# A change to a kernel

A Trainium2 kernel in raw Bass. Each change is traced through the code before it is run; then its result is given, and at the end why.

## The inputs

From the reference program:

~~~python
kernel_name = 'mk_conv_seq_d1_conv_nchw256_r4_849ad8'
_drawn_inputs = setup_inputs
def setup_inputs(seed: int=0):
    np.random.seed(seed)
    _w = jnp.asarray
    def _rec_inputs():
        import jax
        import jax.numpy as jnp
        _gk = jax.random.key(seed)
        x = -0.0003957 + 1 * jax.random.normal(jax.random.fold_in(_gk, 1), (16, 64, 56, 56), jnp.float32)
        return x
    x = _rec_inputs()
    def _L0_conv_setup():
        import jax, jax.numpy as jnp
        import numpy as np
        EPS = 1e-05
        CG_GROUPS = 4
        CG_ALPHA = 2.0
        def conv3x3(x, w, stride=1):
            return jax.lax.conv_general_dilated(x, w, window_strides=(stride, stride), padding=((1, 1), (1, 1)), dimension_numbers=('NCHW', 'OIHW', 'NCHW'))
        def qconv_cg(x, w, theta):
            cin = x.shape[1]
            base = cin // CG_GROUPS
            yp = conv3x3(x[:, :base], w[:, :base])
            yr = conv3x3(x[:, base:], w[:, base:])
            d = jax.nn.sigmoid(CG_ALPHA * (yp - theta[None, :, None, None]))
            return yp + d * yr
        def bn(x, gamma, beta, mean, var):
            inv = gamma * jax.lax.rsqrt(var + EPS)
            return x * inv[None, :, None, None] + (beta - mean * inv)[None, :, None, None]
        key = jax.random.key(seed)
        k0, k1, k2 = jax.random.split(key, 3)
        C = 64
        x = jax.random.normal(k0, (16, C, 56, 56), jnp.float32)
        scale = 1.0 / np.sqrt(C * 9)
        w_a = jax.random.normal(k1, (C, C, 3, 3), jnp.float32) * scale
        w_b = jax.random.normal(k2, (C, C, 3, 3), jnp.float32) * scale
        z = jnp.zeros((C,), jnp.float32)
        o = jnp.ones((C,), jnp.float32)
        return dict(x=x, w_a=w_a, theta_a=z, gamma_a=o, beta_a=z, mean_a=z, var_a=o, w_b=w_b, theta_b=z, gamma_b=o, beta_b=z, mean_b=z, var_b=o)
    _L0_conv_all = _L0_conv_setup()
    _L0_conv_in = {k: v for k, v in _L0_conv_all.items() if k in ('w_a', 'theta_a', 'gamma_a', 'beta_a', 'mean_a', 'var_a', 'w_b', 'theta_b', 'gamma_b', 'beta_b', 'mean_b', 'var_b')}
    del _L0_conv_all
    return {'x': x, 'L0_conv_w_a': _L0_conv_in['w_a'], 'L0_conv_theta_a': _L0_conv_in['theta_a'], 'L0_conv_gamma_a': _L0_conv_in['gamma_a'], 'L0_conv_beta_a': _L0_conv_in['beta_a'], 'L0_conv_mean_a': _L0_conv_in['mean_a'], 'L0_conv_var_a': _L0_conv_in['var_a'], 'L0_conv_w_b': _L0_conv_in['w_b'], 'L0_conv_theta_b': _L0_conv_in['theta_b'], 'L0_conv_gamma_b': _L0_conv_in['gamma_b'], 'L0_conv_beta_b': _L0_conv_in['beta_b'], 'L0_conv_mean_b': _L0_conv_in['mean_b'], 'L0_conv_var_b': _L0_conv_in['var_b']}
def setup_inputs(seed=0):
    import zlib
    import numpy as np
    out = dict(_drawn_inputs(seed))
    spreads = {'L0_conv_theta_a': (0.0, 0.428),
     'L0_conv_gamma_a': (1.0, 0.2),
     'L0_conv_beta_a': (0.0, 0.1),
     'L0_conv_mean_a': (0.0, 0.1),
     'L0_conv_var_a': (1.0, 0.2),
     'L0_conv_theta_b': (0.0, 0.352),
     'L0_conv_gamma_b': (1.0, 0.2),
     'L0_conv_beta_b': (0.0, 0.1),
     'L0_conv_mean_b': (0.0, 0.1),
     'L0_conv_var_b': (1.0, 0.2)}
    factors = {}
    for name, (base, spread) in spreads.items():
        noise = np.random.default_rng([zlib.crc32(name.encode()), seed]).standard_normal(out[name].shape)
        drawn = base * np.exp(spread * noise) if base else spread * noise
        out[name] = jnp.asarray(drawn.astype(out[name].dtype))
    for name, factor in factors.items():
        out[name] = (out[name] * factor).astype(out[name].dtype)
    return out
~~~

## The kernel

This version passes the check below. Parts that the changes do not touch are left out, as marked.

~~~python
from contextlib import ExitStack
import concourse.bass as bass
from concourse import mybir
ALU = mybir.AluOpType
ACT = mybir.ActivationFunctionType
F32 = mybir.dt.float32
F32R = mybir.dt.float32r
P = 128
EPS = 1e-5
ALPHA = 2.0
GROUPS = 4
TAPS = 3
BANK = 512
# ... lines 14 to 26 stand in the diff
    assert C == GROUPS * GR and GROUPS * ROWS == P and B % 2 == 0
    SLOTS = H // 2
    XS = SLOTS + 1
    PITCH = W + 1
    HALF = BLK // 2
# ... lines 32 to 39 stand in the diff
        second += [("b", 3 * img + r) for r in range(3)]
        if img == EDGE:
            second.append(("e", 0))
# ... lines 43 to 61 stand in the diff
        nb = len(order) - na
        ready = nb < len(second) and na >= a_needed(second[nb]) and place["a", a_needed(second[nb]) - 1] + MARGIN <= n
        blk = second[nb] if na == NA or ready and order[-1][0] == "a" else ("a", na)
# ... lines 65 to 83 stand in the diff
        if g == 0 or g == bank_groups(b)[0]:
# ... lines 85 to 104 stand in the diff
        def sem(name):
            return ctx.enter_context(nc.semaphore(name))
        x32 = sb("x32", [P, X_IMGS * XS, W])
        x_hi = sb("x_hi", [P, XH_IMGS, 1 + XS * PITCH + 1], F32R)
        x_lo = sb("x_lo", [P, XH_IMGS, 1 + XS * PITCH + 1], F32R)
        h_hi = sb("h_hi", [P, 1 + HRING * PITCH + 1], F32R)
        h_lo = sb("h_lo", [P, 1 + HRING * PITCH + 1], F32R)
        mix = sb("mix", [P, MIX, BLK_B * W])
        rows_out = sb("rows_out", [P, OUT_RING, BLK_B * W])
        EDGE_COLS = 1 + EDGE * PITCH + 1
        NAT, PAD = C * TAPS * TAPS, (TAPS + 1) * TAPS * C * 2
        early = sb("early", [P, 2 * (NAT + PAD)])
        w_nat = [early[0:C, k * NAT:(k + 1) * NAT].rearrange("o (i a b) -> o i a b", a=TAPS, b=TAPS)
                 for k in range(2)]
        w_pad = [early[0:C, 2 * NAT + k * PAD:2 * NAT + (k + 1) * PAD].rearrange(
            "o (r b i q) -> o r b i q", r=TAPS + 1, b=TAPS, q=2) for k in range(2)]
        e_hi = sb("e_hi", [P, 2, EDGE_COLS], F32R)
        e_lo = sb("e_lo", [P, 2, EDGE_COLS], F32R)
        x_edge = early[:, 0:EDGE * W]
        w_hi = [sb(f"w_hi{k}", [P, 2 * TAPS, P], F32R) for k in range(2)]
        w_lo = [sb(f"w_lo{k}", [P, 2 * TAPS, P], F32R) for k in range(2)]
        w_edge_hi = sb("w_edge_hi", [P, 2 * TAPS, P], F32R)
        w_edge_lo = sb("w_edge_lo", [P, 2 * TAPS, P], F32R)
        ident = sb("ident", [C, C])
        prm_rows = sb("prm_rows", [10, C])
        prm_dup = sb("prm_dup", [10, C, 2])
        prm = sb("prm", [P, 2, 5])
        veps = sb("veps", [P, 2])
        rvar = sb("rvar", [P, 2])
        rstd0 = sb("rstd0", [P, 2])
        sq = sb("sq", [P, 2])
        corr = sb("corr", [P, 2])
        rstd = sb("rstd", [P, 2])
        inv = sb("inv", [P, 2])
        mi = sb("mi", [P, 2])
        shift = sb("shift", [P, 2])
        gate_bias = sb("gate_bias", [P, 2])
        psum_flat = ctx.enter_context(nc.psum_tensor("acc", [P, 8 * BANK], F32))
        psum = psum_flat[:].rearrange("p (b n) -> p b n", n=BANK)
        w_landed = [sem(f"w_landed{c}") for c in "ab"]
        prm_landed = sem("prm_landed")
# ... lines 146 to 151 stand in the diff
        prmdup_ready = sem("prmdup_ready")
        prmT_ready = sem("prmT_ready")
        rvar_ready = sem("rvar_ready")
        rstd0_ready = sem("rstd0_ready")
        prm_chain = sem("prm_chain")
        consts_ready = sem("consts_ready")
# ... lines 158 to 164 stand in the diff
        visit_done = [sem(f"visit_done{g}") for g in range(GROUPS)]
        gate_ready = sem("gate_ready")
        gated_ready = sem("gated_ready")
        mixed_ready = sem("mixed_ready")
        h_ready = sem("h_ready")
        hhi_ready = sem("hhi_ready")
        hlo_ready = sem("hlo_ready")
        resid_ready = sem("resid_ready")
        out_ready = sem("out_ready")
        out_stored = [sem(f"out_stored{n}") for n in range(OUT_RING)]
        wedge_zero = sem("wedge_zero")
        wedge_ready = sem("wedge_ready")
        ecols_zero = sem("ecols_zero")
        edges_ready = sem("edges_ready")
        x_edge_landed = [sem(f"x_edge_landed{n}") for n in range(NE)]
        def slots(tile, t, k):
            return tile[:, 1 + t * PITCH:1 + (t + k) * PITCH].rearrange("p (s w) -> p s w", w=PITCH)
        def rows_of(bank, blk):
            first, k = bank * BANK, slots_of(blk)
            if leading(blk):
                at = psum_flat[:, first:first + k * PITCH]
            elif bank:
                at = psum_flat[:, first - 1:first - 1 + k * PITCH]
            else:
                return psum_flat[:, 0:k * PITCH].rearrange("p (s w) -> p s w", w=PITCH)[:, :, :W]
            return at.rearrange("p (s w) -> p s w", w=PITCH)[:, :, 1:]
        def yr_rows(b):
            return rows_of(b % YR_BANKS, order[b])
        def yp_rows(b):
            return rows_of(YR_BANKS + b % YP_BANKS, order[b])
        def mixed(b):
            return mix[:, b % MIX, 0:slots_of(order[b]) * W]
# ... lines 197 to 203 stand in the diff
                return slots(tile, t, k)[:, :, 1:1 + W]
# ... lines 205 to 224 stand in the diff
        def rows_at(tile, slot0, dram, img, q, s0, s1):
            if q == 0:
                lo, hi, back = max(s0, 1), s1, 1
            else:
                lo, hi, back = s0, min(s1, SLOTS), 0
            return tile[q:P:2, slot0 + lo:slot0 + hi, :], dram[img, 1 - q, :, lo - back:hi - back, :]
        def load_x(eng, img, s0, s1, done, parities=(0, 1)):
            for q in parities:
                to, src = rows_at(x32, (img % X_IMGS) * XS, x_rows, img, q, s0, s1)
                eng.dma_start(to, src).then_inc(done, 16)
        @block.sync
        def _(sp):
            def stored(m):
                return out_stored[m % OUT_RING]
            def store(m):
                kind, n = second[m]
                sp.wait_ge(out_ready, m + 1)
                if kind == "e":
                    for q, row in ((0, H - 1), (1, 0)):
                        sp.dma_start(out[n * EDGE:(n + 1) * EDGE, :, row].rearrange("b c w -> c b w"),
                                     rows_out[q:P:2, m % OUT_RING, 0:EDGE * W].rearrange("p (b w) -> p b w", w=W)
                                     ).then_inc(stored(m), 16)
                    return
                img, s0, k = b_slots(n)
                for q in range(2):
                    sp.dma_start(out_rows[img, 1 - q, :, s0 - 1 + q:s0 - 1 + q + k],
                                 rows_out[q:P:2, m % OUT_RING].rearrange("p (s w) -> p s w", w=W)
                                 ).then_inc(stored(m), 16)
            def load_x_edge(n):
                for q, row in ((0, H - 1), (1, 0)):
                    sp.dma_start(x_edge[q:P:2].rearrange("p (b w) -> p b w", w=W),
                                 x[n * EDGE:(n + 1) * EDGE, :, row].rearrange("b c w -> c b w")
                                 ).then_inc(x_edge_landed[n], 16)
# ... lines 258 to 271 stand in the diff
                    img = n // 3 - 1
                    sp.wait_ge(resid_ready, residual_done(img))
                    load_x(sp, img + X_IMGS, 0, XS, x_landed[img % X_IMGS])
                if kind == "b" and n == 3 * EDGE + 6:
                    sp.wait_ge(resid_ready, second_of["e", 0] + 1)
                    load_x_edge(1)
                store(m)
            for n in range(OUT_RING):
# ... lines 280 to 285 stand in the diff
                                    base=0, pattern=[[-1, C]], channel_multiplier=1
                                    ).then_inc(ident_ready, 1)
            rows = [theta_a, gamma_a, beta_a, mean_a, var_a, theta_b, gamma_b, beta_b, mean_b, var_b]
            for n, v in enumerate(rows):
# ... lines 290 to 295 stand in the diff
                nc.gpsimd.memset(t[:].bitcast(F32), 0.0).then_inc(wedge_zero, 1)
                pool.wait_ge(wedge_zero, n + 1)
                pool.wait_ge((whi_ready, wlo_ready)[n], 4)
                for c in range(2):
                    nc.gpsimd.tensor_copy(t[:, c * TAPS:(c + 1) * TAPS, c:P:2],
                                          (w_hi[1], w_lo[1])[n][:, c * TAPS:(c + 1) * TAPS, c:P:2]
                                          ).then_inc(wedge_ready, 1)
            for t in (e_hi, e_lo):
# ... lines 304 to 350 stand in the diff
                img, s, k = b_slots(n)
                at = back + ((img % H_IMGS) * SLOTS + s - 1 + c) * PITCH + dx
                return (h_hi, h_lo)[part][rows, at:at + k * PITCH - back]
# ... lines 354 to 363 stand in the diff
                kind3, tap = divmod(u, 2 * TAPS)
                part, w = ((0, hi), (0, lo), (1, hi))[kind3]
                c, dx = divmod(tap, TAPS)
                bank = YR_BANKS + b % YP_BANKS if g == 0 else b % YR_BANKS
                alone = g == 0
                return pe.matmul(sums(bank, blk), w[g * ROWS:(g + 1) * ROWS, tap],
# ... lines 370 to 387 stand in the diff
                        if kind == "a":
                            pe.wait_ge(xhi_ready, chunks_needed(n))
                            if n == 0:
                                pe.wait_ge(whi_ready, 1)
                        else:
                            pe.wait_ge(hhi_ready, a_needed((kind, n)))
                            if (kind, n) == ("b", 0):
                                pe.wait_ge(hpads_zero, 4)
                            if kind == "e":
                                pe.wait_ge(edges_ready, 2 * len(edge_sources) // NE * (n + 1))
# ... lines 398 to 404 stand in the diff
                    if u == 4 * TAPS and g == bank_groups(b)[0]:
                        if kind == "a":
                            pe.wait_ge(xlo_ready, chunks_needed(n))
                        else:
                            pe.wait_ge(hlo_ready, a_needed((kind, n)))
                    if u == 0 and group_before(g, b):
# ... lines 411 to 419 stand in the diff
                    if u == UNITS - 1:
# ... lines 421 to 457 stand in the diff
                k = 0 if kind == "a" else 1
                act.wait_ge(visit_done[0], visits(0, b))
                if b >= MIX:
                    was, m = order[b - MIX]
                    if was == "a":
                        act.wait_ge(hlo_ready, m + 1)
                    else:
                        act.wait_ge(resid_ready, second_of[was, m] + 1)
                nc.scalar.activation(mix_rows(b), yp_rows(b), ACT.Sigmoid, scale=ALPHA,
                                     bias=gate_bias[:, k:k + 1]).then_inc(gate_ready, 1)
            def finish(b):
                kind, n = order[b]
                if kind == "a":
                    act.wait_ge(mixed_ready, b + 1)
                    nc.scalar.activation(mixed(b), mixed(b), ACT.Relu, scale=inv[:, 0:1],
                                         bias=shift[:, 0:1]).then_inc(h_ready, 1)
                    if n == 0:
                        act.wait_ge(hpads_zero, 4)
                    act.wait_ge(h_ready, n + 1)
                    edges_kept(act, n)
                    nc.scalar.activation(in_middle(h_hi, n), as_block(mixed(b), n), ACT.Copy
                                         ).then_inc(hhi_ready, 1)
                    return
                m = second_of[kind, n]
                act.wait_ge(resid_ready, m + 1)
                rows = rows_out[:, m % OUT_RING, 0:slots_of(order[b]) * W]
# ... lines 484 to 502 stand in the diff
                pads = x32[:, lo * XS:hi * XS].rearrange("p (i s) w -> p i s w", s=XS)
                nc.vector.memset(pads[:, :, 0:XS:XS - 1, :], 0.0).then_inc(xpads_zero, 1)
            zero_x_pads(0, 1)
            zero_x_pads(1, X_IMGS)
            for t in (x_hi, x_lo):
                nc.vector.memset(t[:, :, 0].bitcast(F32), 0.0)
                last = nc.vector.memset(t[:, :, 1::PITCH].bitcast(F32), 0.0)
            last.then_inc(xcols_zero, 1)
            def weights_even(k):
# ... lines 512 to 527 stand in the diff
                ins.then_inc(prm_chain, 1)
# ... lines 529 to 535 stand in the diff
                link(nc.vector.tensor_scalar(veps[:], var, EPS, None, ALU.add))
                nc.vector.reciprocal(rvar[:], veps[:]).then_inc(rvar_ready, 1)
                dve.wait_ge(rstd0_ready, 1)
                link(nc.vector.tensor_tensor(sq[:], rstd0[:], rstd0[:], ALU.mult))
                link(nc.vector.tensor_tensor(corr[:], sq[:], veps[:], ALU.mult))
                link(nc.vector.tensor_scalar(corr[:], corr[:], -0.5, 1.5, ALU.mult, ALU.add))
                link(nc.vector.tensor_tensor(rstd[:], rstd0[:], corr[:], ALU.mult))
                link(nc.vector.tensor_tensor(inv[:], gamma, rstd[:], ALU.mult))
                link(nc.vector.tensor_tensor(mi[:], mean, inv[:], ALU.mult))
# ... lines 545 to 578 stand in the diff
                dve.wait_ge(mixed_ready, b + 1)
                if m >= OUT_RING:
                    dve.wait_ge(out_stored[m % OUT_RING], 32 * (m // OUT_RING))
                if kind == "e":
                    dve.wait_ge(x_edge_landed[n], 32)
                    was = x_edge[:, :]
                else:
                    img, s, k = b_slots(n)
                    t = (img % X_IMGS) * XS + s
                    was = x32[:, t:t + k, :].rearrange("p s w -> p (s w)")
                nc.vector.scalar_tensor_tensor(rows_out[:, m % OUT_RING, 0:slots_of(order[b]) * W], mixed(b),
# ... lines 590 to 615 stand in the diff
    import numpy as _np
    import concourse.bacc as _bacc
    from concourse import mybir as _mybir
    from concourse.bass_utils import run_bass_kernel_spmd as _run
    nc = _bacc.Bacc("TRN2", target_bir_lowering=False, num_devices=1)
    arrays, args = {}, []
    for name in _INS:
        a = _np.ascontiguousarray(inputs[name])
        arrays[f"in_{name}_dram"] = a
        args.append(nc.dram_tensor(f"in_{name}_dram", a.shape, _mybir.dt.from_np(a.dtype), kind="ExternalInput").ap())
    shape = inputs["x"].shape
    args.append(nc.dram_tensor("out_0_dram", shape, _mybir.dt.from_np(_np.dtype("float32")), kind="ExternalOutput").ap())
# ... lines 628 to 630 left out
~~~

## The check

Each version is built for the chip and then run in the instruction-level simulator with its race detector on. The run must end, and the outputs must be finite and agree with the reference within bounds. A version can fail by a data race, a semaphore race, a deadlock, NaN or inf, wrong values, a read of memory that it has not written, or a refusal by the build. The simulator fills memory that was never written with NaN and refuses most reads of bytes that still belong to an earlier tile. The race detector takes semaphore waits and drains, with what follows from them, as order. Queue order serves between TensorE's matmuls and transposes, except in the row-tile case below; on another engine it does not order a compute instruction's write after an earlier compute instruction's read, whatever the distance. It also counts as data races, when nothing orders them, two engines on one PSUM bank and 32-partition quadrant, reads included; two matmuls from different row tiles of one tiling mode into one bank and quadrant; and two Pool instructions in which different Q7 cores both read or both write the same 16 partitions, the cores being counted from each operand's start partition. A wait on an engine's compute instruction covers its earlier compute instructions. Most reads of SBUF or PSUM bytes last written under another tensor's name are refused, padding included.

## Change 1, to the kernel above

~~~diff
--- before.py
+++ after.py
@@ -14,13 +14,17 @@
 GR = 16
 ROWS = 2 * GR
 BLK, BLK_B = 8, 9
+SHORT, SHORT_PAIRS = 7, 2
 YR_BANKS, YP_BANKS = 5, 3
-TURNS = {4: ((0, 1, 2, 3), (0, 3, 2, 1), (1, 0, 3, 2), (2, 1, 0, 3)),
-         5: ((0, 1, 2, 3, 4), (0, 3, 1, 4, 2), (1, 0, 2, 3, 4), (2, 4, 0, 1, 3))}
+TURNS = ((0, 1, 2, 3), (0, 3, 2, 1), (1, 0, 3, 2), (2, 1, 0, 3))
+ROUND = len(TURNS)
 OFFSET = (20, 0, 6, 12)
+EARLY = 3
+WARM = 10
+W_BANK, W_STEPS = 4, (40, 50)
 XH_IMGS, X_IMGS, H_IMGS, MIX, OUT_RING = 4, 6, 4, 4, 4
 MARGIN = 8
-AHEAD, SOON = 6, 4
+AHEAD, SOON = 8, 4
 def gated_conv_pair_kernel(nc, x, w_a, theta_a, gamma_a, beta_a, mean_a, var_a,
                            w_b, theta_b, gamma_b, beta_b, mean_b, var_b, out):
     B, C, H, W = x.shape
@@ -32,8 +36,17 @@
     HRING = H_IMGS * SLOTS
     EDGE = BLK
     assert BLK_B * PITCH - 1 <= BANK and SLOTS == 3 * BLK + HALF == 3 * BLK_B + 1 and B % EDGE == 0
-    A_PAIR = 7
-    NA = B // 2 * A_PAIR
+    a_slots = []
+    for pair in range(B // 2):
+        size = SHORT if pair < SHORT_PAIRS else BLK
+        for img in (2 * pair, 2 * pair + 1):
+            a_slots += [[(img, t, size)] for t in range(0, SLOTS - size + 1, size)]
+        if SLOTS % size:
+            assert SLOTS % size == HALF
+            a_slots.append([(2 * pair, SLOTS - HALF, HALF), (2 * pair + 1, SLOTS - HALF, HALF)])
+    NA = len(a_slots)
+    a_of = {(img, t): n for n, parts in enumerate(a_slots) for img, first, k in parts
+            for t in range(first, first + k)}
     NB, NE = 3 * B, B // EDGE
     second = []
     for img in range(B):
@@ -43,19 +56,12 @@
     second[-4:] = [second[-3], second[-2], second[-4], second[-1], ("e", 1)]
     def b_slots(n):
         return n // 3, 1 + n % 3 * BLK_B, BLK_B
-    def a_slots(n):
-        pair, r = divmod(n, A_PAIR)
-        if r == A_PAIR - 1:
-            return [(2 * pair, 3 * BLK, HALF), (2 * pair + 1, 3 * BLK, HALF)]
-        return [(2 * pair + r // 3, r % 3 * BLK, BLK)]
-    def a_of(img, slot):
-        return img // 2 * A_PAIR + (A_PAIR - 1 if slot >= 3 * BLK else img % 2 * 3 + slot // BLK)
     def a_needed(blk):
         kind, n = blk
         if kind == "e":
-            return (n + 1) * EDGE // 2 * A_PAIR
+            return a_of[(n + 1) * EDGE - 1, SLOTS - 1] + 1
         img, s0, k = b_slots(n)
-        return max(a_of(img, s) for s in range(s0 - 1, s0 + k)) + 1
+        return max(a_of[img, t] for t in range(s0 - 1, s0 + k)) + 1
     order, place = [], {}
     for n in range(NA + len(second)):
         na = sum(kind == "a" for kind, m in order)
@@ -65,19 +71,13 @@
         place[blk] = n
         order.append(blk)
     TOTAL = len(order)
-    FIVES = TOTAL % 4
-    rounds = [(n, 4) for n in range(0, TOTAL - 5 * FIVES - 4, 4)]
-    rounds += [(TOTAL - 4 - 5 * n, 5) for n in range(FIVES, 0, -1)] + [(TOTAL - 4, 4)]
-    round_of = {first + n: (first, size) for first, size in rounds for n in range(size)}
-    assert sorted(round_of) == list(range(TOTAL))
+    assert TOTAL % ROUND == 0
     def turn(g, b):
-        first, size = round_of[b]
-        return TURNS[size][g].index(b - first)
+        return TURNS[g].index(b % ROUND)
     def visited(g, visit):
-        first, size = round_of[visit]
-        return first + TURNS[size][g][visit - first]
+        return visit // ROUND * ROUND + TURNS[g][visit % ROUND]
     def visits(g, b):
-        return round_of[b][0] + turn(g, b) + 1
+        return b // ROUND * ROUND + turn(g, b) + 1
     def bank_groups(b):
         return sorted(range(1, GROUPS), key=lambda g: turn(g, b) * 18 + OFFSET[g])
     def group_before(g, b):
@@ -85,20 +85,21 @@
             return None
         return bank_groups(b)[bank_groups(b).index(g) - 1]
     def slots_of(blk):
-        return BLK_B if blk[0] == "b" else BLK
+        kind, n = blk
+        return BLK_B if kind == "b" else EDGE if kind == "e" else sum(k for img, t, k in a_slots[n])
     def leading(blk):
-        return 0 if blk[0] == "b" else 1
+        return 1 - slots_of(blk) % 2
     second_of = {blk: n for n, blk in enumerate(second)}
     def residual_done(img):
         return second_of["b", 3 * img + 2] + 1
-    edge_sources = [n for n in range(NA) if n % A_PAIR in (0, 3, A_PAIR - 1)]
-    CHUNKS = ((0, BLK + 1), (BLK + 1, 2 * BLK + 1), (2 * BLK + 1, XS))
-    def chunk_of(n):
-        pair, r = divmod(n, A_PAIR)
-        return None if r == A_PAIR - 1 else (2 * pair + r // 3, r % 3)
+    edge_sources = [n for n, parts in enumerate(a_slots) if parts[0][1] == 0 or parts[0][1] + parts[0][2] == SLOTS]
+    chunks = []
+    for parts in a_slots:
+        img, t, k = parts[0]
+        last = XS if t + k + HALF >= SLOTS else t + k + 1
+        chunks.append((img, t + 1 if t else 0, last) if len(parts) == 1 else None)
     def chunks_needed(n):
-        pair, r = divmod(n, A_PAIR)
-        return 6 * pair + min(r + 1, 6)
+        return sum(c is not None for c in chunks[:n + 1])
     with ExitStack() as ctx:
         def sb(name, shape, dt=F32):
             return ctx.enter_context(nc.sbuf_tensor(name, shape, dt))
@@ -146,6 +147,8 @@
         ident_ready = sem("ident_ready")
         wpad_ready = sem("wpad_ready")
         wpad_odd_ready = sem("wpad_odd_ready")
+        zeros_ready = sem("zeros_ready")
+        warm_done = sem("warm_done")
         wt_ready = sem("wt_ready")
         whi_ready = sem("whi_ready")
         wlo_ready = sem("wlo_ready")
@@ -158,7 +161,7 @@
         xpads_zero = sem("xpads_zero")
         xcols_zero = sem("xcols_zero")
         hpads_zero = sem("hpads_zero")
-        x_first = sem("x_first")
+        x_first = [sem(f"x_first{n}") for n in range(2)]
         x_landed = [sem(f"x_landed{n}") for n in range(X_IMGS)]
         xhi_ready = sem("xhi_ready")
         xlo_ready = sem("xlo_ready")
@@ -197,7 +200,7 @@
         def mix_rows(b):
             return mixed(b).rearrange("p (s w) -> p s w", w=W)
         def in_middle(tile, n):
-            parts = a_slots(n)
+            parts = a_slots[n]
             img, s, k = parts[0]
             t = (img % H_IMGS) * SLOTS + s
             if len(parts) == 1:
@@ -205,20 +208,22 @@
             pair = slots(tile, (img % H_IMGS) * SLOTS, 2 * SLOTS).rearrange("p (i s) w -> p i s w", i=2)
             return pair[:, :, s:s + k, 1:1 + W]
         def as_block(tile, n):
-            if len(a_slots(n)) == 1:
+            if len(a_slots[n]) == 1:
                 return tile.rearrange("p (s w) -> p s w", w=W)
             return tile.rearrange("p (i s w) -> p i s w", i=2, w=W)
-        def x_chunk(img, c):
-            s0, s1 = CHUNKS[c]
+        def x_chunk(n):
+            img, s0, s1 = chunks[n]
             t = (img % X_IMGS) * XS
             return x32[:, t + s0:t + s1, :]
-        def split_chunk(tile, img, c):
-            s0, s1 = CHUNKS[c]
+        def split_chunk(tile, n):
+            img, s0, s1 = chunks[n]
             return slots(tile[:, img % XH_IMGS], s0, s1 - s0)[:, :, 1:1 + W]
         def edges_kept(eng, n):
-            before = [m for m in edge_sources if m <= n - H_IMGS // 2 * A_PAIR]
-            if n in edge_sources and before:
-                eng.wait_ge(edges_ready, 2 * len(before))
+            img, t, k = a_slots[n][0]
+            img += len(a_slots[n]) - 1
+            if n in edge_sources and img >= H_IMGS:
+                kept = a_of[img - H_IMGS, t if t == 0 else SLOTS - 1]
+                eng.wait_ge(edges_ready, 2 * (edge_sources.index(kept) + 1))
         block = ctx.enter_context(nc.Block())
         x_rows = x.rearrange("b c (s q) w -> b q c s w", q=2)
         out_rows = out.rearrange("b c (s q) w -> b q c s w", q=2)
@@ -258,14 +263,16 @@
             sp.dma_start(w_nat[0].rearrange("o i a b -> o (i a b)"),
                          w_a.rearrange("o i a b -> o (i a b)")).then_inc(w_landed[0], 16)
             sp.wait_ge(xpads_zero, 1)
-            load_x(sp, 0, 0, BLK + 1, x_first, (0,))
+            load_x(sp, 0, 0, SHORT + 1, x_first[0], (0,))
+            load_x(sp, 0, SHORT + 1, XS, x_landed[0])
+            sp.wait_ge(xpads_zero, 2)
+            load_x(sp, 1, 0, SHORT + 1, x_first[1])
             sp.dma_start(w_nat[1].rearrange("o i a b -> o (i a b)"),
                          w_b.rearrange("o i a b -> o (i a b)")).then_inc(w_landed[1], 16)
-            load_x(sp, 0, BLK + 1, XS, x_landed[0])
-            sp.wait_ge(xpads_zero, 2)
-            for img in range(1, X_IMGS):
+            load_x(sp, 1, SHORT + 1, XS, x_landed[1])
+            for img in range(2, X_IMGS):
                 load_x(sp, img, 0, XS, x_landed[img])
-            sp.wait_ge(wt_ready, 2)
+            sp.wait_ge(wt_ready, 4)
             load_x_edge(0)
             for m, (kind, n) in enumerate(second):
                 if kind == "b" and n % 3 == 0 and 0 < n and n // 3 - 1 + X_IMGS < B:
@@ -280,6 +287,7 @@
                 sp.wait_ge(out_stored[n], 32 * len(range(n, len(second), OUT_RING)))
         @block.gpsimd
         def _(pool):
+            nc.gpsimd.memset(h_lo[:, 0:BANK].bitcast(F32), 0.0).then_inc(zeros_ready, 1)
             nc.gpsimd.memset(ident[:], 0.0).then_inc(ident_ready, 1)
             pool.wait_ge(ident_ready, 1)
             nc.gpsimd.affine_select(out=ident[:], in_=ident[:], compare_op=ALU.not_equal, fill=1.0,
@@ -290,6 +298,9 @@
                 pool.dma_start(prm_rows[n:n + 1, :], v.rearrange("(a c) -> a c", a=1)
                                ).then_inc(prm_landed, 16)
             for n, t in enumerate((h_hi, h_lo)):
+                if t is h_lo:
+                    pool.wait_ge(zeros_ready, 1)
+                    pool.wait_ge(warm_done, 1)
                 nc.gpsimd.memset(t[:, 0:1].bitcast(F32), 0.0)
                 nc.gpsimd.memset(t[:, 1::PITCH].bitcast(F32), 0.0).then_inc(hpads_zero, 2)
             for n, t in enumerate((w_edge_hi, w_edge_lo)):
@@ -304,47 +315,47 @@
                 nc.gpsimd.memset(t[:].bitcast(F32), 0.0).then_inc(ecols_zero, 1)
             pool.wait_ge(ecols_zero, 2)
             for n in edge_sources:
-                img, s, k = a_slots(n)[0]
-                if img == EDGE and n % A_PAIR == 0:
+                img, s, k = a_slots[n][0]
+                if img == EDGE and s == 0:
                     for g in range(GROUPS):
                         pool.wait_ge(visit_done[g], visits(g, place["e", 0]))
+                pair = len(a_slots[n])
                 for tile, h, ready in ((e_hi, h_hi, hhi_ready), (e_lo, h_lo, hlo_ready)):
                     pool.wait_ge(ready, n + 1)
-                    if n % A_PAIR == A_PAIR - 1:
-                        to = slots(tile[:, 0], img % EDGE, 2)
-                        pair = slots(h, (img % H_IMGS) * SLOTS, 2 * SLOTS).rearrange("p (i s) w -> p i s w", i=2)
-                        nc.gpsimd.tensor_copy(to, pair[:, :, SLOTS - 1]).then_inc(edges_ready, 1)
-                    else:
-                        nc.gpsimd.tensor_copy(slots(tile[:, 1], img % EDGE, 1),
-                                              slots(h, (img % H_IMGS) * SLOTS, 1)).then_inc(edges_ready, 1)
+                    at, to = (SLOTS - 1, tile[:, 0]) if s else (0, tile[:, 1])
+                    src = slots(h, (img % H_IMGS) * SLOTS, pair * SLOTS).rearrange("p (i s) w -> p i s w", i=pair)
+                    nc.gpsimd.tensor_copy(slots(to, img % EDGE, pair), src[:, :, at]).then_inc(edges_ready, 1)
         @block.tensor
         def _(pe):
-            def weights(k, bank):
-                pe.wait_ge(wpad_ready, 3 * k + 3)
-                pe.wait_ge(wpad_odd_ready, k + 1)
-                for c in range(2):
-                    for dx in range(TAPS):
-                        tap = c * TAPS + dx
-                        to = psum[:, bank + tap // 4, tap % 4 * P:(tap % 4 + 1) * P]
-                        to = to.rearrange("p (c q) -> p q c", q=2)
-                        for mq in range(2):
-                            last = pe.transpose(
-                                to[:, mq], w_pad[k][:, 2 * c - mq + 1, dx].rearrange("o i q -> o (i q)"),
-                                ident[:])
+            def weights(k, c, bank):
+                pe.wait_ge(wpad_ready, 4 * k + 3 + c)
+                pe.wait_ge(wpad_odd_ready, 2 * k + 1 + c)
+                for dx in range(TAPS):
+                    to = psum[:, bank, dx * P:(dx + 1) * P].rearrange("p (c q) -> p q c", q=2)
+                    for mq in range(2):
+                        last = pe.transpose(
+                            to[:, mq], w_pad[k][:, 2 * c - mq + 1, dx].rearrange("o i q -> o (i q)"),
+                            ident[:])
                 last.then_inc(wt_ready, 1)
+            pe.wait_ge(zeros_ready, 1)
+            for n in range(WARM):
+                mm = pe.matmul(psum[:, 0, :], h_lo[:, 0:P], h_lo[:, 0:BANK], start=True, stop=True)
+            mm.then_inc(warm_done, 1)
             pe.wait_ge(ident_ready, 2)
-            weights(0, 6)
+            for c in range(2):
+                weights(0, c, 6 + c)
+            pe.wait_ge(warm_done, 1)
             def moving(blk, part, c, dx, g):
                 kind, n = blk
                 rows = slice(g * ROWS, (g + 1) * ROWS)
                 back = 1 - leading(blk)
                 if kind == "a":
                     tile = (x_hi, x_lo)[part]
-                    parts = a_slots(n)
+                    parts = a_slots[n]
                     img, s, k = parts[0]
                     at = back + (s + c) * PITCH + dx
                     if len(parts) == 1:
-                        return tile[rows, img % XH_IMGS, at:at + k * PITCH]
+                        return tile[rows, img % XH_IMGS, at:at + k * PITCH - back]
                     return tile[rows, img % XH_IMGS:img % XH_IMGS + 2, at:at + k * PITCH]
                 if kind == "e":
                     return (e_hi, e_lo)[part][rows, c, dx:dx + EDGE * PITCH]
@@ -354,10 +365,11 @@
             def sums(bank, blk):
                 kind, n = blk
                 to = psum[:, bank, 0:slots_of(blk) * PITCH - 1 + leading(blk)]
-                if kind == "a" and len(a_slots(n)) == 2:
+                if kind == "a" and len(a_slots[n]) == 2:
                     return to.rearrange("p (i w) -> p i w", i=2)
                 return to
             UNITS = 2 * TAPS * 3
+            SPARE = SHORT * PITCH - 1
             def unit(g, b, u):
                 kind, n = blk = order[b]
                 hi, lo = {"a": (w_hi[0], w_lo[0]), "b": (w_hi[1], w_lo[1]), "e": (w_edge_hi, w_edge_lo)}[kind]
@@ -370,18 +382,33 @@
                                  moving(blk, part, c, dx, g),
                                  start=(u == 0 and (alone or g == bank_groups(b)[0])),
                                  stop=(u == UNITS - 1 and (alone or g == bank_groups(b)[-1])))
-            for step in range(UNITS * TOTAL + max(OFFSET)):
-                if step == 13:
-                    pe.wait_ge(wlo_ready, 2)
-                    weights(1, 6)
-                if step == 16:
+            def begins(g, visit):
+                return UNITS * visit + (0 if g == 0 and visit < EARLY else OFFSET[g])
+            steps = {}
+            for g in (1, 2, 3, 0):
+                for visit in range(TOTAL):
+                    for u in range(UNITS):
+                        steps.setdefault(begins(g, visit) + u, []).append((g, visit, u))
+            for step in sorted(steps):
+                if step == 20:
                     pe.wait_ge(prmdup_ready, 2)
-                    pe.transpose(psum[:, 5, 0:10], prm_dup[:].rearrange("n c q -> n (c q)"),
+                    pe.transpose(psum[:, 7, 0:10], prm_dup[:].rearrange("n c q -> n (c q)"),
                                  ident[0:10, 0:10]).then_inc(prmT_ready, 1)
-                for g in (1, 2, 3, 0):
-                    if not 0 <= step - OFFSET[g] < UNITS * TOTAL:
-                        continue
-                    visit, u = divmod(step - OFFSET[g], UNITS)
+                if step in W_STEPS:
+                    c = W_STEPS.index(step)
+                    if c:
+                        pe.wait_ge(wlo_ready, 3)
+                    else:
+                        pe.wait_ge(rvar_ready, 1)
+                    weights(1, c, W_BANK)
+                for g in (2, 3):
+                    if step < OFFSET[g]:
+                        if step == 0:
+                            pe.wait_ge(xhi_ready, 1)
+                            pe.wait_ge(whi_ready, 1)
+                        pe.matmul(psum[:, g - 1, 0:SPARE], w_hi[0][g * ROWS:(g + 1) * ROWS, 0],
+                                  x_hi[g * ROWS:(g + 1) * ROWS, 0, 1:1 + SPARE], start=True, stop=True)
+                for g, visit, u in steps[step]:
                     b = visited(g, visit)
                     kind, n = order[b]
                     if u == 0 and g == bank_groups(b)[0]:
@@ -398,7 +425,7 @@
                                 pe.wait_ge(wedge_ready, 4)
                         if b >= YR_BANKS:
                             pe.wait_ge(gated_ready, b - YR_BANKS + 1)
-                    if b == 0 and g == 1 and u == 4:
+                    if b == 0 and g == 1 and u == TAPS:
                         pe.wait_ge(whi_ready, 2)
                     if b == 0 and g == 1 and u == 2 * TAPS:
                         pe.wait_ge(wlo_ready, 2)
@@ -411,9 +438,11 @@
                         pe.wait_ge(visit_done[group_before(g, b)], visits(group_before(g, b), b))
                     if g == 0 and u == 0 and b >= YP_BANKS:
                         pe.wait_ge(mixed_ready, b - YP_BANKS + 1)
-                    if g == 0 and u == 0 and b == 0:
+                    if g == 0 and u == 0 and b == 1:
+                        pe.wait_ge(wlo_ready, 2)
+                    if g == 0 and u == 0 and b == 2:
                         pe.wait_ge(rvar_ready, 1)
-                    if g == 0 and u == 0 and b == 1:
+                    if u == 0 and b == 4 and g == bank_groups(b)[0]:
                         pe.wait_ge(whi_ready, 4)
                         pe.wait_ge(wlo_ready, 4)
                     mm = unit(g, b, u)
@@ -421,37 +450,42 @@
                         mm.then_inc(visit_done[g], 1)
         @block.scalar
         def _(act):
-            def weights_hi(k, bank):
-                act.wait_ge(wt_ready, k + 1)
-                for lo, hi in ((0, 4), (4, 6)):
-                    nc.scalar.activation(w_hi[k][:, lo:hi].rearrange("p t m -> p (t m)"),
-                                         psum[:, bank + lo // 4, 0:(hi - lo) * P], ACT.Copy
-                                         ).then_inc(whi_ready, 1)
+            def weights_hi(k, c, bank):
+                act.wait_ge(wt_ready, 2 * k + c + 1)
+                nc.scalar.activation(w_hi[k][:, c * TAPS:(c + 1) * TAPS].rearrange("p t m -> p (t m)"),
+                                     psum[:, bank, 0:TAPS * P], ACT.Copy).then_inc(whi_ready, 1)
             def weights_odd(k):
                 act.wait_ge(w_landed[k], 16)
-                nc.scalar.activation(w_pad[k][:, 0:3, :, :, 1], w_nat[k][:].rearrange("o i a b -> o a b i"),
-                                     ACT.Copy).then_inc(wpad_odd_ready, 1)
-            def split_hi(img, c):
-                if img == 0 and c == 0:
-                    act.wait_ge(x_first, 32)
-                elif c == (1 if img == 0 else 0):
+                for lo, hi in ((0, 2), (2, 3)):
+                    nc.scalar.activation(w_pad[k][:, lo:hi, :, :, 1],
+                                         w_nat[k][:, :, lo:hi].rearrange("o i a b -> o a b i"),
+                                         ACT.Copy).then_inc(wpad_odd_ready, 1)
+            def split_hi(n):
+                if chunks[n] is None:
+                    return
+                img, s0, s1 = chunks[n]
+                if img < 2 and s0 == 0:
+                    act.wait_ge(x_first[img], 32)
+                elif s0 == (SHORT + 1 if img < 2 else 0):
                     act.wait_ge(x_landed[img % X_IMGS], 32 * (img // X_IMGS + 1))
-                nc.scalar.activation(split_chunk(x_hi, img, c), x_chunk(img, c), ACT.Copy
-                                     ).then_inc(xhi_ready, 1)
+                nc.scalar.activation(split_chunk(x_hi, n), x_chunk(n), ACT.Copy).then_inc(xhi_ready, 1)
             act.wait_ge(xpads_zero, 1)
-            load_x(nc.scalar, 0, 0, BLK + 1, x_first, (1,))
+            load_x(nc.scalar, 0, 0, SHORT + 1, x_first[0], (1,))
             weights_odd(0)
             act.wait_ge(xcols_zero, 1)
-            split_hi(0, 0)
-            weights_hi(0, 6)
+            split_hi(0)
+            for c in range(2):
+                weights_hi(0, c, 6 + c)
+            for n in range(1, SOON):
+                split_hi(n)
             weights_odd(1)
-            for n in range(1, SOON):
-                split_hi(*chunk_of(n))
-            weights_hi(1, 6)
             act.wait_ge(rvar_ready, 2)
             nc.scalar.activation(rstd0[:], rvar[:], ACT.Sqrt).then_inc(rstd0_ready, 1)
-            for n in range(SOON, AHEAD):
-                split_hi(*chunk_of(n))
+            for n in range(SOON, AHEAD - 2):
+                split_hi(n)
+            for c in range(2):
+                weights_hi(1, c, W_BANK)
+                split_hi(AHEAD - 2 + c)
             act.wait_ge(consts_ready, 1)
             def gate(b):
                 kind, n = order[b]
@@ -484,19 +518,18 @@
                 nc.scalar.activation(rows, rows, ACT.Relu, bias=shift[:, 1:2]).then_inc(out_ready, 1)
             def split_ahead(b):
                 kind, n = order[b]
-                if kind == "a" and n + AHEAD < NA and chunk_of(n + AHEAD):
-                    split_hi(*chunk_of(n + AHEAD))
-            for first, size in rounds:
-                for j in range(size):
-                    gate(first + j)
-                    split_ahead(first + j)
-                    if 0 < j < size - 1:
-                        finish(first + j - 1)
-                    if j == size - 2 and first + size < TOTAL:
-                        finish(first + j)
-                if first + size == TOTAL:
-                    finish(first + size - 2)
-                finish(first + size - 1)
+                if kind == "a" and n + AHEAD < NA:
+                    split_hi(n + AHEAD)
+            for first in range(0, TOTAL, ROUND):
+                for b in range(first, first + 3):
+                    gate(b)
+                for b in range(first, first + 2):
+                    finish(b)
+                gate(first + 3)
+                for b in range(first + 2, first + 4):
+                    finish(b)
+                for b in range(first, first + 4):
+                    split_ahead(b)
         @block.vector
         def _(dve):
             def zero_x_pads(lo, hi):
@@ -512,16 +545,17 @@
                 for q in range(2):
                     nc.vector.memset(w_pad[k][:, TAPS * q, :, :, q], 0.0).then_inc(wpad_ready, 1)
                 dve.wait_ge(w_landed[k], 16)
-                nc.vector.tensor_copy(w_pad[k][:, 1:4, :, :, 0], w_nat[k][:].rearrange("o i a b -> o a b i")
-                                      ).then_inc(wpad_ready, 1)
+                for lo, hi in ((0, 1), (1, 3)):
+                    nc.vector.tensor_copy(w_pad[k][:, lo + 1:hi + 1, :, :, 0],
+                                          w_nat[k][:, :, lo:hi].rearrange("o i a b -> o a b i")
+                                          ).then_inc(wpad_ready, 1)
             weights_even(0)
-            def weights_lo(k, bank):
-                dve.wait_ge(whi_ready, 2 * k + 2)
-                for lo, hi in ((0, 4), (4, 6)):
-                    part = w_hi[k][:, lo:hi].rearrange("p t m -> p (t m)")
-                    nc.vector.tensor_tensor(w_lo[k][:, lo:hi].rearrange("p t m -> p (t m)"),
-                                            psum[:, bank + lo // 4, 0:(hi - lo) * P], part.bitcast(F32),
-                                            ALU.subtract).then_inc(wlo_ready, 1)
+            def weights_lo(k, c, bank):
+                dve.wait_ge(whi_ready, 2 * k + c + 1)
+                part = w_hi[k][:, c * TAPS:(c + 1) * TAPS].rearrange("p t m -> p (t m)")
+                nc.vector.tensor_tensor(w_lo[k][:, c * TAPS:(c + 1) * TAPS].rearrange("p t m -> p (t m)"),
+                                        psum[:, bank, 0:TAPS * P], part.bitcast(F32),
+                                        ALU.subtract).then_inc(wlo_ready, 1)
             chain = [0]
             def link(ins):
                 chain[0] += 1
@@ -529,7 +563,7 @@
                 dve.wait_ge(prm_chain, chain[0])
             def batch_norms():
                 dve.wait_ge(prmT_ready, 1)
-                nc.vector.tensor_copy(prm[:].rearrange("p k n -> p (k n)"), psum[:, 5, 0:10]
+                nc.vector.tensor_copy(prm[:].rearrange("p k n -> p (k n)"), psum[:, 7, 0:10]
                                       ).then_inc(rvar_ready, 1)
                 dve.wait_ge(rvar_ready, 1)
                 theta, gamma, beta, mean, var = (prm[:, :, n] for n in range(5))
@@ -545,34 +579,36 @@
                 link(nc.vector.tensor_tensor(shift[:], beta, mi[:], ALU.subtract))
                 nc.vector.tensor_scalar(gate_bias[:], theta, -ALPHA, None, ALU.mult
                                         ).then_inc(consts_ready, 1)
-            split = [0]
-            def split_lo(img, c):
-                split[0] += 1
-                dve.wait_ge(xhi_ready, split[0])
-                nc.vector.tensor_tensor(split_chunk(x_lo, img, c), x_chunk(img, c),
-                                        split_chunk(x_hi, img, c).bitcast(F32), ALU.subtract
-                                        ).then_inc(xlo_ready, 1)
-            weights_even(1)
-            weights_lo(0, 6)
-            split_lo(0, 0)
+            def split_lo(n):
+                if chunks[n] is None:
+                    return
+                dve.wait_ge(xhi_ready, chunks_needed(n))
+                nc.vector.tensor_tensor(split_chunk(x_lo, n), x_chunk(n), split_chunk(x_hi, n).bitcast(F32),
+                                        ALU.subtract).then_inc(xlo_ready, 1)
+            for c in range(2):
+                weights_lo(0, c, 6 + c)
+            split_lo(0)
+            split_lo(1)
             dve.wait_ge(prm_landed, 160)
             for q in range(2):
                 nc.vector.tensor_copy(prm_dup[:, :, q], prm_rows[:]).then_inc(prmdup_ready, 1)
-            for n in range(1, SOON):
-                split_lo(*chunk_of(n))
-            weights_lo(1, 6)
+            for n in range(2, SOON):
+                split_lo(n)
+            weights_even(1)
             batch_norms()
-            for n in range(SOON, AHEAD):
-                split_lo(*chunk_of(n))
-            def mix_sums(b):
+            for n in range(SOON, AHEAD - 2):
+                split_lo(n)
+            for c in range(2):
+                weights_lo(1, c, W_BANK)
+                split_lo(AHEAD - 2 + c)
+            def gated(b):
                 dve.wait_ge(gate_ready, b + 1)
                 last = bank_groups(b)[-1]
                 dve.wait_ge(visit_done[last], visits(last, b))
                 nc.vector.tensor_tensor(mix_rows(b), mix_rows(b), yr_rows(b), ALU.mult).then_inc(gated_ready, 1)
+            def summed(b):
                 dve.wait_ge(gated_ready, b + 1)
                 nc.vector.tensor_tensor(mix_rows(b), mix_rows(b), yp_rows(b), ALU.add).then_inc(mixed_ready, 1)
-                if order[b][0] != "a":
-                    residual(b)
             def residual(b):
                 kind, n = order[b]
                 m = second_of[kind, n]
@@ -590,26 +626,32 @@
                                                inv[:, 1:2], was, ALU.mult, ALU.add).then_inc(resid_ready, 1)
             def low_parts(b):
                 kind, n = order[b]
-                if kind != "a":
-                    return
                 dve.wait_ge(hhi_ready, n + 1)
                 edges_kept(dve, n)
                 nc.vector.tensor_tensor(in_middle(h_lo, n), as_block(mixed(b), n),
                                         in_middle(h_hi, n).bitcast(F32), ALU.subtract
                                         ).then_inc(hlo_ready, 1)
+            def leave(b):
+                if order[b][0] == "a":
+                    low_parts(b)
+                else:
+                    residual(b)
             def split_ahead(b):
                 kind, n = order[b]
-                if kind == "a" and n + AHEAD < NA and chunk_of(n + AHEAD):
-                    split_lo(*chunk_of(n + AHEAD))
-            for first, size in rounds:
-                for j in range(size):
-                    split_ahead(first + j)
-                    mix_sums(first + j)
-                    if 0 < j < size - 1:
-                        low_parts(first + j - 1)
-                    if j == size - 2:
-                        low_parts(first + j)
-                low_parts(first + size - 1)
+                if kind == "a" and n + AHEAD < NA:
+                    split_lo(n + AHEAD)
+            for first in range(0, TOTAL, ROUND):
+                for b in range(first, first + 3):
+                    gated(b)
+                    summed(b)
+                for b in range(first, first + 2):
+                    leave(b)
+                gated(first + 3)
+                summed(first + 3)
+                for b in range(first + 2, first + 4):
+                    leave(b)
+                for b in range(first, first + 4):
+                    split_ahead(b)
 _PARAMS = [f"L0_conv_{n}_{c}" for c in "ab" for n in ("w", "theta", "gamma", "beta", "mean", "var")]
 _INS = ["x"] + _PARAMS
 def kernel(**inputs):
~~~

### Trace

1. Hunks in order.
 - Constants: `SHORT, SHORT_PAIRS = 7, 2`, one `TURNS`, `EARLY`, `WARM`, `W_BANK, W_STEPS`, `AHEAD` 6 to 8.
 - `a_slots` becomes a list with a map `a_of`; `NA`, `a_needed` follow.
 - Rounds of four only.
 - `slots_of`, `leading`, `edge_sources`, `chunks` are derived from `a_slots`.
 - New semaphores `zeros_ready`, `warm_done`; `x_first` becomes two.
 - `x_chunk`, `split_chunk`, `edges_kept` take block numbers.
 - SP loads images 0 and 1 in two pieces; `load_x_edge(0)` waits `wt_ready` 4.
 - Pool: zeroing of `h_lo[:, 0:BANK]`, a wait before the h pads, rewritten edge copies.
 - PE: warm matmuls in bank 0, weights by c (banks 6, 7, then 4), parameter transpose in bank 7, spare matmuls in banks 1 and 2, `begins`/`steps`, moved waits.
 - ACT and DVE: split weight copies, new order inside a round.

2. Block counts. H = 56, SLOTS = 28. Pairs 0 and 1: 4 blocks of 7 per image, no remainder, 8 per pair, a0 to a15. Pairs 2 to 7: 3 + 3 + 1 half block = 7 each. NA = 16 + 42 = 58, `second` has 48 + 2 = 50, TOTAL = 108, divisible by 4. The assert holds.

3. Geometry of a 7-slot block. `leading` is 0, back is 1; `moving` gives 7*57 - 1 = 398 columns, `sums` 398. Last read for s = 21, c = 1, dx = 2 starts at 1 + 1254 + 2 = 1257 and ends at 1655, the row length 1 + 29*57 + 1. Chunks are (0,8), (8,15), (15,22), (22,29) for short images and (0,9), (9,17), (17,29) for others: full coverage.

4. First weights. `weights(0, c)` reads `w_pad` rows 1, 0 for c = 0 and 3, 2 for c = 1. `wpad_ready` 3 covers two memsets and the copy of row 1, 4 adds rows 2 and 3; odd copies cover rows 0, 1 then 2. For k = 1 the waits are 7, 8 and 3, 4. Every row has its writer before the read.

5. Do the warm matmuls clash with block 0 in bank 0? They read `h_lo` zeroed under its own name, after `zeros_ready`. `pe.wait_ge(warm_done, 1)` stands before the main steps, so the full-height tile is finished before 32-row tiles write bank 0. Pool rewrites h_lo pads only after `warm_done`.

6. Spare matmuls: g = 2 writes bank 1 in steps 0 to 5, g = 3 writes bank 2 in steps 0 to 11. The first real user of bank 1 is block 1 by g = 2 at step 6; of bank 2, block 2 by g = 3 at step 12. Same row tile in each case, and the next group waits `visit_done` of that one. Inputs: `xhi_ready` 1 covers slots 0 to 7, `whi_ready` 1 covers tap 0.

7. Banks 6, 7, 4. Group 0 enters bank 6 for block 1 after `wlo_ready` 2, bank 7 for block 2 after `rvar_ready` 1, which follows the DVE read of the parameters. The parameter transpose at step 20 waits `prmdup_ready` 2, later on DVE than both `weights_lo(0, ...)`. In bank 4, c = 1 waits `wlo_ready` 3, and block 4 waits both counts at 4. Separated.

8. Can step 50 deadlock? It needs `weights_lo(1, 0)`, which needs `whi_ready` 3, which needs `wt_ready` 3 from step 40. Step 40 needs `rvar_ready` 1, after step 20. Blocks up to there need chunks 0 to 3 only, split before on ACT and DVE. No cycle.

9. The order list, for x32 reuse. a0 to a8 take 0 to 8, b0 is 9, then the kinds alternate up to b11 at 31 and a20 at 32. b12 needs a17 (26 + 8 = 34), so a21 is 33, b12 34, a22 35, b13 36. b14 needs a22 (35 + 8 = 43): a23 to a28 take 37 to 42, b14 43, a29 44. Image 10 (block 37) is split at a29, position 44, round 11; its load needs b14, round 10. Image 11 is split at a32, position 50, and needs b17 at 49, whose finish precedes the splits of that round. Tight, but it ends. Continuing, e0 lands at position 69.

10. Edge rows. `edge_sources` is now every block that starts at slot 0 or ends at SLOTS. Pairs 0 and 1 give a0, a3, a4, a7, a8, a11, a12, a15: 8. Each later pair gives 3: a16, a19, a22; a23, a26, a29; and so on. The total is 8 + 18 = 26, and each source raises `edges_ready` twice.

11. Does the reader's count still match? The unchanged line is `pe.wait_ge(edges_ready, 2 * len(edge_sources) // NE * (n + 1))`. For e0: 2*26 // 2 * 1 = 26, thirteen sources. Block e0 reads images 0 to 7, which have 8 + 6 = 14 sources, hence 28. Before the change it was 24 sources, 24 for half of them, exact. Now the halves are uneven: 14 and 12.

12. The fourteenth source is a29, the half block of images 6 and 7. Pool copies it with `nc.gpsimd.tensor_copy(slots(to, img % EDGE, pair), src[:, :, at])` into `e_hi[:, 0]` and `e_lo[:, 0]`, slots 6 and 7, raising counts 27 and 28. The e0 matmuls read `(e_hi, e_lo)[part][rows, c, dx:dx + EDGE * PITCH]` with c = 0, so those bytes too.

13. Does another wait order them? PE's `hhi_ready` 30 and `hlo_ready` 30 order the h rows before both, not Pool's copy before PE. `edges_kept` on ACT and DVE: a37 waits for a23, a40 for a26 (26 counts); the first wait for 28 is a43, which overwrites slot 27 of images 6 and 7, at position 72, round 18. e0 is in round 17, so that wait does not precede its first reads. The Pool wait on `visit_done` for e0 comes at a30, after the a29 copies, and orders nothing toward PE. The Trainium skill's overview states that engines run in parallel and meet only through semaphores, so distance in time is no order here. For e1 the wait is 52 of 52.

14. Remaining: `load_x_edge(0)` overlays w_nat[0], whose DVE and ACT readers precede `wt_ready` 4. x_hi reuse: image 8 is split at a22 after `finish` of that block waited `mixed_ready`. Both hold.

15. Forecast: the only fault found is the short wait before e0, 26 against 28. Pool's copies for a29 and PE's reads of e_hi and e_lo stand unordered on every schedule. The values would probably be right, since a29 sits 25 positions earlier, but the race detector should report a data race.

Verdict before the run: it fails with a data race (chance of passing: 4 in 100).

### Result

The version failed with a data race.

~~~text
RaceCondition: Single-core race (core 0)
READ(e_hi) without proper synchronization with prior op WRITE(e_hi) which is Pool instruction #57, but this READ is only synchronized with Pool instructions through #56.
Prior Instruction I-351 :  PL TensorCopy wait:S[hhi_ready]>=30 out=[dt.float32r@e_hi_set+343:[[916, 128], [1, 114]]] in=[dt.float32r@h_hi_set+4732:[[6386, 128], [1596, 2], [1, 57]]]  update:S[edges_ready]++1
Current Instruction I-5776 :  PE Matmult wait:S[gated_ready]>=65 out=[dt.float32@acc_set+2048:[[4096, 128], [1, 456]]] in=[dt.float32r@e_hi_set+58624:[[916, 32], [1, 456]], dt.float32r@w_edge_hi_set+49152:[[768, 32], [1, 128]]] start_tensor_calc=True stop_tensor_calc=False tile_size=(32, 128) tile_position=(64, 0) 
~~~

## Trying a fix

Steps 10 to 13 found this fault. The read at `gated_ready` 65 is block 69, e0, group 2. The unordered write, to `e_hi` 343, is Pool's copy for a29, which raises count 27. The wait must count the fourteen sources of images 0 to 7.

~~~diff
--- before.py
+++ after.py
@@ -422,5 +422,6 @@
                                 pe.wait_ge(hpads_zero, 4)
                             if kind == "e":
-                                pe.wait_ge(edges_ready, 2 * len(edge_sources) // NE * (n + 1))
+                                pe.wait_ge(edges_ready, 2 * sum(m < a_needed(blk) for m in edge_sources)
+                                           if False else 2 * sum(m < a_needed((kind, n)) for m in edge_sources))
                                 pe.wait_ge(wedge_ready, 4)
                         if b >= YR_BANKS:
~~~

placeholder Chance of passing: 88 in 100.

The patched version passed the check.

The run confirms the wait for 28 before e0 and 52 before e1, for the checker only, as the patched version was not run on a chip. It cures the fault and gives up only the unsafe overlap with a29's copies. The arm before `if False` is dead. If evaluated it would not match: `blk` there is the enclosing build loop's last block, giving 52 for e0. The forecast "placeholder" predicts nothing.

## Why change 1 failed

A wait that divides a total evenly holds only while each part raises the same number of increments. That follows from the code. The Trainium skill's overview adds that engines are ordered only by semaphores. Before the change every pair gave 3 sources, so 24 was exact for images 0 to 7.

A chip can be harmed: if Pool lags, the matmul reads the zeros of the earlier memset in those slots. No run printed here shows a wrong value.

The trace in hindsight. The trace's forecast was right, and by the real cause. Step 11 decided it, and steps 12 and 13 closed the escapes through `hhi_ready` and `edges_kept`. Recounted, these hold: 58 a-blocks, 108 blocks in all, 26 sources, a29 at position 44 and e0 at 69. Step 12's `e_lo` half (count 28) is not in the message, so no run shows that pair racing. The patched version passing the same check settles the doubts weighed in steps 5 to 9 and 14, for the checker only.

To carry over. When a change makes work blocks uneven between parts of a batch, recount every semaphore wait that divides a total evenly, such as `2 * len(edge_sources) // NE`, against the increments that part really raises.
